# A change to a kernel

A Trainium2 kernel in raw Bass. Each change is traced through the code before it is run; then its result is given, and at the end why.

## The inputs

The reference program's inputs, by name, type and shape:

~~~text
x: float32 [8, 128, 512]
ctx_4096: float32 [8, 128, 512]
mask_Bx1x4096_ff1: float32 [8, 1, 512]
L0_xattn_Wq: float32 [64, 128]
L0_xattn_bq: float32 [64]
L0_xattn_Wk: float32 [64, 128]
L0_xattn_bk: float32 [64]
L0_xattn_Wv: float32 [64, 128]
L0_xattn_bv: float32 [64]
L0_xattn_Wo: float32 [128, 64]
L0_xattn_bo: float32 [128]
L0_ffn_gate_w: float32 [16, 512]
L0_ffn_bias: float32 [16]
L0_ffn_Wg: float32 [16, 256, 512]
L0_ffn_Wu: float32 [16, 256, 512]
L0_ffn_Wd: float32 [16, 512, 256]
L0_ffn_Sg: float32 [256, 512]
L0_ffn_Su: float32 [256, 512]
L0_ffn_Sd: float32 [512, 256]
L1_xattn_Wq: float32 [512, 512]
L1_xattn_bq: float32 [512]
L1_xattn_Wk: float32 [512, 512]
L1_xattn_bk: float32 [512]
L1_ffn_W: float32 [512, 512]
L1_ffn_bias: float32 [512]
L1_ffn_calib_min: float32 [512]
L1_ffn_calib_max: float32 [512]
L2_xattn_Wq: float32 [512, 512]
L2_xattn_Wk: float32 [512, 128]
L2_xattn_Wv: float32 [512, 128]
L2_xattn_Wo: float32 [512, 512]
L2_ffn_A: float32 [8, 16, 512]
L2_ffn_B: float32 [8, 512, 16]
L2_ffn_Wr: float32 [8, 512]
L2_ffn_br: float32 [8]
L3_ffn_gate_w: float32 [512, 8]
L3_ffn_up_w: float32 [512, 1024]
L3_ffn_down_w: float32 [1024, 512]
L3_ffn_fc1_w: float32 [512, 256]
L3_ffn_fc2_w: float32 [256, 512]
L3_ffn_expert_w: float32 [256, 256]
L3_ffn_ln_gamma: float32 [512]
L3_ffn_ln_beta: float32 [512]
~~~

## The kernel

This version passes the check below. Parts that the changes do not touch are left out, as marked.

~~~python
import concourse.bass as bass
from concourse import mybir
from contextlib import ExitStack
F32 = mybir.dt.float32
F32R = mybir.dt.float32r
BF16 = mybir.dt.bfloat16
ALU = mybir.AluOpType
ACT = mybir.ActivationFunctionType
AX = mybir.AxisListType
P = 128
B = 8
D = 512
NC = D // P
T = B * P
# ... lines 15 to 22 left out
        self.nc, self.ctx, self.dram, self.sems = nc, ctx, dram, []
# ... lines 24 to 34 left out
    def sem(self, name):
        self.sems.append(self.nc.alloc_semaphore(name=name))
        return self.sems[-1]
    def prefetch(self, sp, name, sources=None):
# ... lines 39 to 57 left out
def sbuf(nc, scope, name, shape, dt=F32):
    return scope.enter_context(nc.sbuf_tensor(name, shape, dt))
class Norm:
    def __init__(self, core, scope, name, stat=None, mv=None, rs=None):
        self.core = core
# ... lines 63 to 88 left out
    def dve(self, dve, b):
        self.stats(dve, b, self.core.x[:, b, :])
# ... lines 91 to 94 left out
class NormTurned:
    def __init__(self, core, scope, name, hi, lo, bank=0, rows=2):
        self.core, self.hi, self.lo, self.first_bank, self.rows = core, hi, lo, bank, rows
        self.xn = sbuf(core.nc, scope, f"{name}_turn_xn", [P, rows, D])
        self.xn_ready = core.sem(f"{name}_xn_ready")
        self.turned = core.sem(f"{name}_turned")
# ... lines 101 to 106 left out
    def act(self, act, batches=range(B)):
        for b in batches:
            act.wait_ge(self.turned, b + 1)
            act.copy(self.tile(self.hi, b), self.bank(b)).then_inc(self.hi_ready, 1)
# ... lines 111 to 119 left out
    def dve(self, dve, batches=range(B)):
        for b in batches:
            if b >= self.rows:
                dve.wait_ge(self.turned, b - self.rows + 1)
            dve.tensor_scalar(self.xn[:, b % self.rows, :], self.core.x[:, b, :], self.core.mean(b),
                              self.core.rstd(b), ALU.subtract, ALU.mult)\
               .then_inc(self.xn_ready, 1)
            if b >= 1:
                self.rest(dve, b - 1)
            if b == B - 1:
                self.rest(dve, b)
# ... lines 131 to 134 left out
class Weights:
    def __init__(self, core, name, pieces):
        self.core, self.name, self.pieces, self.raw = core, name, pieces, core.raw
# ... lines 138 to 145 left out
    def prefetch(self, sp, sources=None):
        sp.wait_ge(self.lo_ready, len(self.pieces))
        self.core.prefetch(sp, self.name, sources)
    def split_hi(self, act, pieces=None):
        for i in range(len(self.pieces)) if pieces is None else pieces:
# ... lines 151 to 153 left out
            act.copy(hi, self.raw[:, i % 2, 0:src.shape[1]]).then_inc(self.hi_ready, 1)
# ... lines 155 to 190 left out
def l0_attention(core):
    nc, dram, ps = core.nc, core.dram, core.psum
    scale = float(A0_DH) ** -0.5
    with ExitStack() as lay:
# ... lines 195 to 207 left out
        with ExitStack() as part:
# ... lines 209 to 211 left out
            xn = sbuf(nc, part, "a0_xn", [P, 2, D])
# ... lines 213 to 224 left out
            ahead = Ahead(core, part, "a0")
# ... lines 226 to 271 left out
            with nc.Block(no_gpsimd_drain=True) as block:
# ... lines 273 to 296 left out
                def _(pool):
# ... lines 298 to 331 left out
                    ahead.pool(pool)
                @block.scalar
                def _(act):
                    act.wait_ge(first_loaded, 16)
                    act.copy(cols[:, :], first_cols).then_inc(cols_ready, 1)
# ... lines 337 to 358 left out
                    def take_out(u):
# ... lines 360 to 362 left out
                        act.copy(osb[:, u % 2, :], ps[:, V_BANK, :]).then_inc(o_ready, 1)
# ... lines 364 to 386 left out
                def _(dve):
                    def normalise(b):
# ... lines 389 to 391 left out
                        dve.tensor_scalar(xn[:, b % 2, :], core.x[:, b, :], core.mean(b),
# ... lines 393 to 413 left out
                    def values_biased(b):
# ... lines 415 to 418 left out
                        dve.tensor_tensor(
# ... lines 420 to 422 left out
                            bv.rearrange("p (h d) -> p h d", h=A0_HEADS).unsqueeze(1)
                            .broadcast_to([P, A0_WINS, A0_HEADS, A0_DH]),
                            ALU.add).then_inc(v_ready, 1)
                    def divide(u):
# ... lines 427 to 430 left out
                        dve.tensor_tensor(
# ... lines 432 to 434 left out
                            rec[:, :, :].unsqueeze(3).broadcast_to([P, A0_WINS, A0_PER_GROUP, A0_DH]),
# ... lines 436 to 485 left out
                    for b in range(B):
# ... lines 487 to 494 left out
                        ahead.dve(dve, b)
                @block.tensor
                def _(pe):
                    def project(u):
# ... lines 499 to 505 left out
                        pe.matmul(ps[:, K_BANK, :], wk[:, g * P:(g + 1) * P], xn[:, b % 2, :], start=True, stop=True)
                        pe.matmul(ps[:, Q_BANK, :], wq[:, g * P:(g + 1) * P], xn[:, b % 2, :], start=True,
# ... lines 508 to 606 left out
                    turn_back(0)
                    for b in range(B):
                        if b + 1 < B:
# ... lines 610 to 615 stand in the diff
F0_GU = NC * 2 * F0_I
F0_JOBS = 2 * F0_IC
FIRST = 0
F0_PICKS = B * F0_TOPK
F0_TILES = (T * F0_TOPK + F0_E * (P - 1)) // P
F0_BUFS = 3
# ... lines 622 to 629 left out
    core.next = 1 - core.next
    norm = Ahead(core, scope, "second")
    core.next = 1 - core.next
    return norm
def l0_ffn(core):
    nc, dram, ps = core.nc, core.dram, core.psum
    with ExitStack() as lay:
        hi = sbuf(nc, lay, "f0_xn_hi", [P, NC, T], F32R)
        lo = sbuf(nc, lay, "f0_xn_lo", [P, NC, T], F32R)
        turned = NormTurned(core, lay, "f0", hi, lo, bank=4, rows=B)
        ahead = Ahead(core, lay, "f0")
# ... lines 641 to 644 left out
        logit = sbuf(nc, lay, "f0_logit", [F0_E, T])
# ... lines 646 to 651 left out
        before = sbuf(nc, lay, "f0_before", [P, 2 * P], BF16)
        score = sbuf(nc, lay, "f0_score", [P, B, F0_E])
        top = sbuf(nc, lay, "f0_top", [P, B, 8])
# ... lines 655 to 661 stand in the diff
        earlier = sbuf(nc, lay, "f0_earlier", [P, F0_E, F0_E])
        first = sbuf(nc, lay, "f0_first", [P, F0_E])
        ends = sbuf(nc, lay, "f0_ends", [P, F0_E])
        place = sbuf(nc, lay, "f0_place", [P, B, F0_E])
        picked = sbuf(nc, lay, "f0_picked", [P, B, F0_TOPK, F0_E])
# ... lines 667 to 671 left out
        owner_f = sbuf(nc, lay, "f0_owner_f", [P, F0_TILES])
# ... lines 673 to 688 left out
        target = sbuf(nc, lay, "f0_target", [P, F0_TILES], mybir.dt.uint32)
        token_base = sbuf(nc, lay, "f0_token_base", [P, F0_TILES], mybir.dt.uint32)
        token = sbuf(nc, lay, "f0_token", [P, F0_TILES], mybir.dt.uint32)
# ... lines 692 to 694 left out
        with ExitStack() as early:
            dn_hi = sbuf(nc, early, "f0_dn_hi", [P, F0_IC, D], F32R)
            dn_lo = sbuf(nc, early, "f0_dn_lo", [P, F0_IC, D], F32R)
            z_hi = sbuf(nc, early, "f0_z_hi", [P, F0_IC, T], F32R)
            z_lo = sbuf(nc, early, "f0_z_lo", [P, F0_IC, T], F32R)
# ... lines 700 to 706 left out
        sbuf(nc, lay, "f0_gu_end", [P, 2 * P + 2 * P + RAW])
        def flat(w):
# ... lines 709 to 716 stand in the diff
        t_sil, t_z = sil[:, :, 0:F0_I], z[:, :, 0:F0_I]
        t_zt = z[:, :, F0_I:].rearrange("p i (c s) -> p i c s", c=F0_IC)
        loaded = core.sem("f0_gate_loaded")
        rows_stored = core.sem("f0_rows_stored")
# ... lines 721 to 730 left out
        dn_hi_ready, dn_lo_ready = core.sem("f0_dn_hi_ready"), core.sem("f0_dn_lo_ready")
        gu_done = core.sem("f0_gu_done")
# ... lines 733 to 741 stand in the diff
        t_turned = core.sem("f0_t_turned")
        t_x_hi_ready, t_x_lo_ready = core.sem("f0_t_x_hi_ready"), core.sem("f0_t_x_lo_ready")
# ... lines 744 to 746 left out
        t_y_done, t_y_ready = core.sem("f0_t_y_done"), core.sem("f0_t_y_ready")
        Y_BANK, Y_BANKS, PLACE_BANK, LOGITS = 4, 2, 6, 7
        X_BANK, GU_BANK, ZT_BANK, TY_BANK = 0, 2, 4, 6
# ... lines 750 to 754 left out
        a_scale = float(D) ** -0.5
# ... lines 756 to 768 left out
        A_XN = F0_BUFS * F0_IC
# ... lines 770 to 785 left out
        def a_keys(half, m):
            return turned.xn[:, (B - 1 if half == 0 else HB - 1) - m, :]
        with nc.Block(no_gpsimd_drain=True) as block:
            @block.sync
            def _(sp):
                sp.dma_start(gate[:, :, :], dram["f0_gate"]).then_inc(loaded, 16)
                sp.dma_start(bias[:, :], dram["f0_bias"]).then_inc(loaded, 16)
                sp.dma_start(const[:, :], dram["f0_const"]).then_inc(loaded, 16)
# ... lines 794 to 802 stand in the diff
                    new = sp.value_load(opens[0:1, t:t + 1], min_val=0, max_val=1)
                    if t >= F0_BUFS:
                        sp.wait_ge(t_gu_lo_ready, t - F0_BUFS + 1)
                    sp.dma_start(t_gu[:, bass.ds(i, 1), :, :].rearrange("p i c n -> p (i c n)"),
                                 dram["f0_gu"][bass.ds(e, 1)].rearrange("e p n -> p (e n)"), cond=new)\
                      .then_inc(t_gu_loaded[t % F0_BUFS], 16)
                def load_dn(t):
# ... lines 810 to 812 left out
                    sp.dma_start(t_dn[:, t % F0_BUFS, :, :].rearrange("p c n -> p (c n)"),
                                 dram["f0_dn"][bass.ds(e, 1)].rearrange("e p n -> p (e n)"))\
# ... lines 815 to 842 left out
                        sp.dma_start(core.raw[:, 1, 0:src.shape[1]], src).then_inc(cols_prefetched, 16)
                sp.wait_ge(gu_lo_ready, 1)
# ... lines 845 to 854 stand in the diff
                        load_dn(t - 1)
# ... lines 856 to 868 stand in the diff
                    ic, cols = job_place(j)
                    act.wait_ge(gu_done, j + 1)
# ... lines 871 to 874 left out
                    if j == 0:
                        act.copy(flat_dn(dn_hi), dn).then_inc(dn_hi_ready, 1)
                    act.wait_ge(z_ready, j + 1)
                    act.copy(z_hi[:, ic, cols], z[:, j % 2, :]).then_inc(z_hi_ready, 1)
                def tile_x(t):
# ... lines 880 to 882 left out
                    act.copy(t_x_hi[:, t % 2, :, :], ps[:, X_BANK + t % 2, :].rearrange("p (c s) -> p c s", c=NC))\
                       .then_inc(t_x_hi_ready, 1)
                def tile_gu_hi(t):
# ... lines 886 to 889 left out
                    act.copy(t_gu_hi[t % 2], t_gu[:, bass.ds(i, 1), :, :].rearrange("p i c n -> p (i c n)"))\
                       .then_inc(t_gu_hi_ready, 1)
                def tile_silu(t):
                    act.wait_ge(t_gu_done, t + 1)
                    if t >= 2:
                        act.wait_ge(t_z_ready, t - 1)
                    act.activation(t_sil[:, t % 2, :], ps[:, GU_BANK + t % 2, 0:F0_I], ACT.Silu)\
# ... lines 897 to 905 stand in the diff
                def take_keys(n):
                    half, m = divmod(n, KEY_JOBS)
                    act.wait_ge(a_keys_done, n + 1)
                    bank = JOB_BANK + n % 2
                    if m == NC:
                        ins = act.activation(a_row[:, half * HT:(half + 1) * HT], ps[0:1, bank, :], ACT.Identity,
# ... lines 912 to 919 stand in the diff
                def take_rows(b):
                    act.wait_ge(a_turned, b + 1)
                    if b >= 2:
                        act.wait_ge(a_scores_done, b - 1)
                    act.copy(a_xt[:, b % 2, :, :], ps[:, XT_BANK + b % 2, :].rearrange("p (c s) -> p c s", c=NC))\
                       .then_inc(a_xt_ready, 1)
                def exponentials(b):
# ... lines 927 to 929 left out
                    act.activation(a_e[:, b % 2, :], ps[:, S_BANK, 0:P], ACT.Exp, bias=a_negmax[:, b:b + 1],
                                   scale=1.0, accum_out=a_total[:, b:b + 1]).then_inc(a_exp_ready, 1)
                def take_turned(b):
# ... lines 933 to 935 left out
                    act.copy(a_et[:, b % 2, :], ps[:, ET_BANK, 0:P]).then_inc(a_et_ready, 1)
                turned.act(act, range(0, 2))
                act.copy(flat(gu_hi), gu).then_inc(gu_hi_ready, 1)
                act.wait_ge(loaded, 64)
                act.copy(gate_hi[:, :, :], gate[:, :, :]).then_inc(gate_hi_ready, 1)
                turned.act(act, range(2, B))
                for h in range(HALVES):
                    act.wait_ge(logits_done, h + 1)
                    act.copy(logit[:, h * HT:(h + 1) * HT], ps[0:F0_E, LOGITS - h, :]).then_inc(logit_ready, 1)
# ... lines 945 to 978 left out
            def _(pool):
# ... lines 980 to 983 left out
                for j in range(F0_JOBS):
# ... lines 985 to 988 left out
                    if j == 0:
                        pool.wait_ge(dn_hi_ready, 1)
# ... lines 991 to 1008 stand in the diff
                    if t + F0_BUFS < F0_TILES:
                        gather(t + F0_BUFS)
# ... lines 1011 to 1015 left out
                for b in range(A_XN):
                    ahead.scale(pool, b)
                for s in range(B + 1):
                    if s + A_XN < B:
                        ahead.scale(pool, s + A_XN)
# ... lines 1021 to 1024 left out
            def _(dve):
# ... lines 1026 to 1031 left out
                def add(b):
                    dve.wait_ge(y_done, b + 1)
                    dve.tensor_tensor(core.x[:, b, :], ps[:, Y_BANK + b % Y_BANKS, :], core.x[:, b, :],
                                      ALU.add).then_inc(y_added, 1)
                steps = 0
                def after(instruction):
                    nonlocal steps
                    steps += 1
                    instruction.then_inc(step, 1)
                    dve.wait_ge(step, steps)
                def choose():
                    dve.wait_ge(sigmoid_ready, 1)
                    after(dve.tensor_tensor(score[:, :, :], score[:, :, :],
                                            bias[:, :].unsqueeze(1).broadcast_to([P, B, F0_E]), ALU.add))
                    for b in range(B):
                        ins = dve.max(top[:, b, :], score[:, b, :])
                    after(ins)
                    for b in range(B):
                        ins = dve.max_index(top_at[:, b, :], top[:, b, :], score[:, b, :])
                    after(ins)
                    after(dve.tensor_tensor(
                        pick[:, :, :, :], top_at[:, :, 0:F0_TOPK].unsqueeze(3).broadcast_to([P, B, F0_TOPK, F0_E]),
                        expert_no.unsqueeze(1).unsqueeze(1).broadcast_to([P, B, F0_TOPK, F0_E]), ALU.is_equal))
                    dve.memset(chosen[:, B, :], 0.0)
                    with nc.allow_low_precision("a sum of zeros and at most one 1"):
                        dve.tensor_reduce(chosen[:, 0:B, :], pick[:, :, :, :].rearrange("p b k e -> p b e k"),
                                          AX.X, ALU.add).then_inc(chosen_ready, 1)
                def weigh():
# ... lines 1060 to 1067 stand in the diff
                    after(dve.tensor_tensor(more[:, :, :], count.unsqueeze(2).broadcast_to([P, F0_E, B]),
                                            tokens_no.unsqueeze(1).broadcast_to([P, F0_E, B]), ALU.is_gt))
                    after(dve.tensor_reduce(tiles[:, :], more[:, :, :], AX.X, ALU.add))
                    after(dve.tensor_tensor(earlier[:, :, :], lower.rearrange("p (e f) -> p e f", e=F0_E),
                                            tiles[:, :].unsqueeze(1).broadcast_to([P, F0_E, F0_E]), ALU.mult))
                    after(dve.tensor_reduce(first[:, :], earlier[:, :, :], AX.X, ALU.add))
                    dve.tensor_tensor(ends[:, :], first[:, :], tiles[:, :], ALU.add)
                    after(dve.scalar_tensor_tensor(
                        out=place[:, :, :], in0=first[:, :].unsqueeze(1).broadcast_to([P, B, F0_E]),
                        scalar=float(P), in1=ps[:, PLACE_BANK, 0:B * F0_E].rearrange("p (b e) -> p b e", b=B),
                        op0=ALU.mult, op1=ALU.add))
                    dve.tensor_tensor(past[:, :, :], tile_no.unsqueeze(2).broadcast_to([P, F0_TILES, F0_E]),
                                      ends[:, :].unsqueeze(1).broadcast_to([P, F0_TILES, F0_E]), ALU.is_ge)
                    after(dve.tensor_tensor(picked[:, :, :, :], pick[:, :, :, :],
                                            place[:, :, :].unsqueeze(2).broadcast_to([P, B, F0_TOPK, F0_E]),
                                            ALU.mult))
                    dve.tensor_reduce(owner_f[:, :], past[:, :, :], AX.X, ALU.add)
                    after(dve.tensor_reduce(slot[:, :], picked[:, :, :, :].rearrange("p b k e -> p (b k) e"),
                                            AX.X, ALU.add))
                    dve.tensor_scalar(owner[:, :], owner_f[:, :], 1.0, float(F0_E), ALU.add, ALU.min)\
                       .then_inc(owner_ready, 1)
                    after(dve.tensor_scalar(some[:, :], tiles[:, :], 0.0, None, ALU.is_gt))
                    after(dve.tensor_tensor(past_some[:, :, :], past[:, :, :],
                                            some[:, :].unsqueeze(1).broadcast_to([P, F0_TILES, F0_E]), ALU.mult))
# ... lines 1092 to 1102 left out
                def send(b):
                    n = slice(b * F0_TOPK, (b + 1) * F0_TOPK)
                    dve.tensor_tensor(at_row[:, n, :], slot_row[:, n].unsqueeze(2).broadcast_to([P, F0_TOPK, P]),
                                      slot_no.unsqueeze(1).broadcast_to([P, F0_TOPK, P]), ALU.is_equal)
                    after(dve.tensor_tensor(
                        at_tile[:, n, :], slot_tile[:, n].unsqueeze(2).broadcast_to([P, F0_TOPK, F0_TILES]),
                        tile_no.unsqueeze(1).broadcast_to([P, F0_TOPK, F0_TILES]), ALU.is_equal))
                    dve.tensor_scalar(sent[:, n, 0, :], at_tile[:, n, :], row_no, None, ALU.mult)
                    for k in range(F0_TOPK):
                        ins = dve.tensor_scalar(sent[:, b * F0_TOPK + k, 1, :], at_tile[:, b * F0_TOPK + k, :],
                                                float(b * F0_TOPK + k - F0_PICKS), None, ALU.mult)
                    ins.then_inc(sent_ready, 1)
                def tokens():
# ... lines 1116 to 1121 left out
                    after(dve.scalar_tensor_tensor(out=target[:, :], in0=target_f[:, :], scalar=float(T * F0_TOPK),
                                                   in1=unused[:, :], op0=ALU.add, op1=ALU.add))
                    after(dve.tensor_scalar(token_base[:, :], target[:, :], 9, 7, ALU.logical_shift_right,
                                            ALU.logical_shift_left))
                    dve.scalar_tensor_tensor(out=token[:, :], in0=target[:, :], scalar=P - 1, in1=token_base[:, :],
                                             op0=ALU.bitwise_and, op1=ALU.bitwise_or).then_inc(token_ready, 1)
                def tile_gu_lo(t):
                    i = dve.value_load(buffer[0:1, t:t + 1], min_val=0, max_val=F0_BUFS - 1)
                    dve.wait_ge(t_gu_hi_ready, t + 1)
                    dve.tensor_tensor(t_gu_lo[t % 2], t_gu[:, bass.ds(i, 1), :, :].rearrange("p i c n -> p (i c n)"),
# ... lines 1132 to 1143 left out
                def tile_zt(t):
                    dve.wait_ge(t_z_turned, t + 1)
                    if t >= 2:
                        dve.wait_ge(t_y_done, t - 1)
# ... lines 1148 to 1159 stand in the diff
                        dve.wait_ge(t_y_done, F0_TILES)
                    if b >= A_XN:
                        dve.wait_ge(a_turned, b - A_XN + 1)
                    dve.tensor_scalar(a_xn[:, b % A_XN, :], core.x[:, b, :], ahead.mean(b), ahead.rstd(b),
# ... lines 1164 to 1199 left out
                    q_after(dve.tensor_copy(row_scales(core), q_scale[:, :]))
                def join_biases(t):
# ... lines 1202 to 1213 stand in the diff
                    n = t - Q_FROM
                    if 0 <= n < NC:
# ... lines 1216 to 1245 left out
                for t in range(F0_TILES):
                    tile_z(t)
# ... lines 1248 to 1270 stand in the diff
                        maxima(s)
                    if s >= 1:
                        add_attended(s - 1)
            @block.tensor
            def _(pe):
# ... lines 1276 to 1286 left out
                def down():
                    pe.wait_ge(dn_lo_ready, 1)
                    for b in range(B):
                        if b % HB == 0:
                            pe.wait_ge(z_lo_ready, F0_IC * (b // HB + 1))
                        if b >= Y_BANKS:
                            pe.wait_ge(y_added, b - Y_BANKS + 1)
# ... lines 1294 to 1323 left out
                def tokens():
                    for n in range(F0_PICKS):
                        if n % F0_TOPK == 0:
                            pe.wait_ge(sent_ready, n // F0_TOPK + 1)
# ... lines 1328 to 1331 left out
                def tile_turn(t):
                    pe.wait_ge(t_rows_loaded[t % F0_BUFS], 16 * (t // F0_BUFS + 1))
# ... lines 1334 to 1337 left out
                    for c in range(NC):
                        mm = pe.transpose(ps[:, X_BANK + t % 2, c * P:(c + 1) * P],
                                          t_rows[:, t % F0_BUFS, c * P:(c + 1) * P], core.ident[:, :])
# ... lines 1341 to 1362 left out
                def tile_down(t):
                    pe.wait_ge(t_dn_loaded[t % F0_BUFS], 16 * (t // F0_BUFS + 1))
                    pe.wait_ge(t_zt_ready, t + 1)
                    if t >= 2:
                        pe.wait_ge(t_y_ready, t - 1)
                    for c in range(F0_IC):
                        mm = pe.matmul(ps[:, TY_BANK + t % 2, :], t_zt[:, t % 2, c, :], t_dn[:, t % F0_BUFS, c, :],
# ... lines 1370 to 1400 left out
                def turn_rows(b):
# ... lines 1402 to 1404 left out
                    for c in range(NC):
                        mm = pe.transpose(ps[:, XT_BANK + b % 2, c * P:(c + 1) * P],
                                          a_xn[:, b % A_XN, c * P:(c + 1) * P], core.ident[:, :])
# ... lines 1408 to 1425 left out
                def attend(b):
# ... lines 1427 to 1429 left out
                    if b < 2:
                        pe.wait_ge(t_y_ready, F0_TILES - 1 + b)
# ... lines 1432 to 1452 left out
                pe.wait_ge(y_added, B)
# ... lines 1454 to 1476 left out
        core.next = 1 - core.next
def chunked(w):
    return w.rearrange("p c n -> p (c n)")
def l1_ffn(core):
    nc, dram, ps = core.nc, core.dram, core.psum
    with ExitStack() as lay:
# ... lines 1483 to 1488 left out
        xn = sbuf(nc, lay, "f1_xn", [P, B, D])
# ... lines 1490 to 1501 left out
        ahead = Ahead(core, lay, "f1")
# ... lines 1503 to 1513 left out
        with nc.Block(no_gpsimd_drain=True) as block:
# ... lines 1515 to 1519 left out
            def _(pool):
# ... lines 1521 to 1523 left out
                for b in range(B):
# ... lines 1525 to 1533 left out
                    if b >= 1:
                        ahead.scale(pool, b - 1)
                ahead.scale(pool, B - 1)
# ... lines 1537 to 1573 left out
            def _(act):
                act.wait_ge(negmean_ready, 1)
                def centre(b):
                    act.activation(xn[:, b, :], core.x[:, b, :], ACT.Identity, bias=negmean[:, b:b + 1],
# ... lines 1578 to 1580 left out
                for c in range(NC):
                    act.wait_ge(w_turned, c + 1)
                    act.copy(wt[:, c, :].rearrange("p (m n) -> p m n", m=NC), turned_bank(c)).then_inc(wt_ready, 1)
# ... lines 1584 to 1586 left out
                act.copy(row_scale[:, :], ps[:, 2, :]).then_inc(rs_ready, 1)
                def take_product(b):
# ... lines 1589 to 1591 left out
                    act.mul(y[:, b % 3, :], ps[:, 4 + b % 2, :], cs[:, b:b + 1]).then_inc(y_taken, 1)
                for b in range(B):
# ... lines 1594 to 1596 left out
                    act.copy(xt[:, b % 2, :, :], turned_bank(b)).then_inc(xt_ready, 1)
# ... lines 1598 to 1600 left out
            def _(dve):
                steps = 0
                def after(instruction):
                    nonlocal steps
                    steps += 1
                    instruction.then_inc(step, 1)
                    dve.wait_ge(step, steps)
# ... lines 1608 to 1613 left out
                def clip(half):
                    for b in range(half * HB, (half + 1) * HB):
                        dve.wait_ge(centred, b + 1)
                        after(dve.scalar_tensor_tensor(out=xn[:, b, :], in0=xn[:, b, :], scalar=core.rstd(b),
                                                       in1=low, op0=ALU.mult, op1=ALU.max))
                        after(dve.tensor_tensor(xn[:, b, :], xn[:, b, :], high, ALU.min))
                        dve.tensor_reduce(mn[:, b:b + 1], xn[:, b, :], AX.X, ALU.min)
                        ins = dve.tensor_reduce(mxm[:, b:b + 1], xn[:, b, :], AX.X, ALU.max)
# ... lines 1622 to 1634 left out
                def quantise(b):
                    p, one = b % 2, slice(b, b + 1)
                    if b >= 2:
                        dve.wait_ge(xq_ready, b - 1)
                    after(dve.tensor_scalar(xr[:, p, :], xn[:, b, :], cs_inv[:, one], ROUND, ALU.mult, ALU.add))
# ... lines 1640 to 1691 left out
def l2_project(core, q_st, k_st, v):
    nc, dram, ps = core.nc, core.dram, core.psum
    with ExitStack() as part:
        hi = sbuf(nc, part, "a2_xn_hi", [P, NC, T], F32R)
        lo = sbuf(nc, part, "a2_xn_lo", [P, NC, T], F32R)
        turned = NormTurned(core, part, "a2", hi, lo)
# ... lines 1698 to 1729 left out
        def stack_tile(n, i):
            kind, half, m = jobs[n]
            rows = slice(half * HT, (half + 1) * HT)
            return k_st[:, i, rows] if kind == "k" else q_st[:, m * A2_REP + i, rows]
        with nc.Block(no_gpsimd_drain=True) as block:
# ... lines 1735 to 1749 left out
            def _(act):
                def part_of(n):
# ... lines 1752 to 1754 left out
                    act.copy(part_hi[:, n % 2, :], ps[:, 2 + n % 2, :]).then_inc(hi_ready, 1)
# ... lines 1756 to 1817 left out
            def _(pe):
                def project(n):
                    kind, half, m = jobs[n]
# ... lines 1821 to 1831 left out
                def stacks(n):
                    kind = jobs[n][0]
# ... lines 1834 to 1865 left out
def l2_attend(core, q_st, k_st, v):
    nc, dram, ps = core.nc, core.dram, core.psum
    scale = float(A2_DH) ** -0.5
    with ExitStack() as part:
# ... lines 1870 to 1872 left out
        on = sbuf(nc, part, "a2_on", [P, 2, A2_KV, A2_REP, A2_DH])
# ... lines 1874 to 1882 left out
        ahead = Ahead(core, part, "a2")
# ... lines 1884 to 1900 left out
        with nc.Block(no_gpsimd_drain=True) as block:
# ... lines 1902 to 1910 left out
            def _(act):
                def take_out(u):
# ... lines 1913 to 1915 left out
                    act.copy(osb[:, u % 2, :], ps[:, O_BANK + u % 2, :]).then_inc(o_ready, 1)
# ... lines 1917 to 2078 left out
def l2_ffn(core):
    nc, dram, ps = core.nc, core.dram, core.psum
    with ExitStack() as lay:
        hi = sbuf(nc, lay, "f2_xn_hi", [P, NC, T], F32R)
        lo = sbuf(nc, lay, "f2_xn_lo", [P, NC, T], F32R)
        turned = NormTurned(core, lay, "f2", hi, lo)
# ... lines 2085 to 2091 left out
        weight = sbuf(nc, lay, "f2_weight", [P, B, F2_H])
# ... lines 2093 to 2100 left out
        ahead = Ahead(core, lay, "f2")
# ... lines 2102 to 2115 left out
        with nc.Block(no_gpsimd_drain=True) as block:
# ... lines 2117 to 2126 left out
            def _(act):
                def take_low(h):
                    act.wait_ge(low_done, h + 1)
                    act.copy(low[:, rows_of(h)], ps[:, LOW_BANK + h, :]).then_inc(low_ready, 1)
# ... lines 2131 to 2143 left out
                act.activation(weight[:, :, :], weight[:, :, :], ACT.Exp).then_inc(exp_ready, 1)
                take_low(1)
                for h in range(HALVES):
                    act.wait_ge(lt_ready, h + 1)
                    act.copy(lt_hi[:, rows_of(h)], lt[:, rows_of(h)]).then_inc(lt_hi_ready, 1)
# ... lines 2149 to 2190 left out
                def after(instruction):
                    nonlocal steps
                    steps += 1
                    instruction.then_inc(step, 1)
                    dve.wait_ge(step, steps)
# ... lines 2196 to 2230 left out
def l3_attention(core):
    nc, dram, ps = core.nc, core.dram, core.psum
    scale = float(P) ** -0.5
    with ExitStack() as lay:
# ... lines 2235 to 2243 left out
        xn = sbuf(nc, lay, "a3_xn", [P, 2, D])
# ... lines 2245 to 2250 left out
        total = sbuf(nc, lay, "a3_total", [P, A3_JOBS])
        inv = sbuf(nc, lay, "a3_inv", [P, A3_JOBS])
        ahead = Ahead(core, lay, "a3")
# ... lines 2254 to 2265 left out
        with nc.Block(no_gpsimd_drain=True) as block:
# ... lines 2267 to 2285 left out
            def _(act):
                def query_hi(b):
# ... lines 2288 to 2290 left out
                    act.copy(q_hi[:, b % 2, :], xn[:, b % 2, :]).then_inc(q_hi_ready, 1)
                def exp(j):
# ... lines 2293 to 2295 left out
                    act.activation(e[:, j % 2, :], ps[:, S_BANK + j % 2, :], ACT.Exp,
                                   bias=shift[:, j:j + 1], scale=1.0,
                                   accum_out=total[:, j:j + 1]).then_inc(exp_ready, 1)
                def take_turned(j):
# ... lines 2300 to 2302 left out
                    act.copy(columns(et, j), turned_bank(j)).then_inc(et_ready, 1)
# ... lines 2304 to 2314 left out
            def _(dve):
# ... lines 2316 to 2326 left out
                def invert(j):
                    dve.wait_ge(exp_ready, j + 1)
                    dve.reciprocal(inv[:, j:j + 1], total[:, j:j + 1]).then_inc(inv_ready, 1)
# ... lines 2330 to 2402 left out
def l3_ffn(core):
    nc, dram, ps = core.nc, core.dram, core.psum
    with ExitStack() as lay:
        hi = sbuf(nc, lay, "f3_xn_hi", [P, NC, T], F32R)
        lo = sbuf(nc, lay, "f3_xn_lo", [P, NC, T], F32R)
        turned = NormTurned(core, lay, "f3", hi, lo)
# ... lines 2409 to 2424 left out
        top = sbuf(nc, lay, "f3_top", [P, B, F3_E])
# ... lines 2426 to 2464 left out
        with nc.Block() as block:
# ... lines 2466 to 2499 left out
            def _(act):
                def evacuate(n):
                    half, kind, m = jobs[n]
                    if kind == "joined":
                        act.wait_ge(job_done, n + 1)
                        act.copy(routed[0][:, half * F3_LC + m, :], ps[:, JOB_BANK + n % 2, :]).then_inc(hi_ready, 1)
# ... lines 2506 to 2516 left out
                def take_side(b):
# ... lines 2518 to 2521 left out
                    act.mul(side, ps[:, SIDE_BANK + b % 2, :], rw[:, b:b + 1]).then_inc(side_ready, 1)
                act.copy(gate[0][:, :, :], gate_raw).then_inc(gate_hi_ready, 1)
                turned.act(act, range(0, 2))
                act.wait_ge(product_done, 1)
                act.copy(chunked(joined[0][:, :, :]),
# ... lines 2527 to 2530 left out
                for half in range(HALVES):
                    while n < UNTIL[half]:
# ... lines 2533 to 2540 left out
                        if n == PER_HALF - 3:
                            for i in range(HALVES):
                                act.wait_ge(logits_done, i + 1)
                                act.copy(logit[:, i * HT:(i + 1) * HT], ps[0:F3_E, G_BANK + i, :])\
# ... lines 2545 to 2549 left out
            def _(dve):
                def evacuate(n):
                    half, kind, m = jobs[n]
                    if kind == "joined":
# ... lines 2554 to 2584 left out
                def routing():
                    dve.wait_ge(logits_turned, 1)
                    for b in range(B):
                        ins = dve.max(top[:, b, :], ps[:, G_BANK, b * F3_E:(b + 1) * F3_E])
                    ins.then_inc(top_ready, 1)
                    dve.wait_ge(top_ready, 1)
                    dve.tensor_tensor(rw[:, :], top[:, :, 0], top[:, :, 1], ALU.add).then_inc(rw_ready, 1)
# ... lines 2592 to 2614 left out
            def _(pe):
# ... lines 2616 to 2622 left out
                def product(n):
                    half, kind, m = jobs[n]
# ... lines 2625 to 2630 left out
                    for c in range(NC):
                        if kind == "up":
# ... lines 2633 to 2703 left out
def more_layouts(a, out, np):
# ... lines 2705 to 2714 left out
    out["f0_gate"] = a["L0_ffn_gate_w"].T.reshape(NC, P, F0_E).transpose(1, 0, 2)
    out["f0_bias"] = np.broadcast_to(a["L0_ffn_bias"], (P, F0_E))
    tri = np.zeros((F0_E, F0_E), f32)
    tri[np.tril_indices(F0_E, -1)] = 1.0
    out["f0_const"] = np.concatenate([np.broadcast_to(row, (P, row.size)) for row in (
        np.arange(P, dtype=f32), np.arange(F0_TILES, dtype=f32), np.arange(F0_E, dtype=f32),
        P * np.arange(B, dtype=f32), tri.reshape(-1))] + [np.arange(P, dtype=f32)[:, None],
        np.arange(P, dtype=f32)[:, None] + P * (np.arange(F0_TILES, dtype=f32) % 4)], 1)
    out["f0_before"] = np.concatenate([np.triu(np.ones((P, P), f32), 1), np.ones((P, P), f32)], 1)
    halves = a["ctx_4096"].reshape(HALVES, HB, P, D)
    out["ctx_turned"] = np.stack([rows(h.reshape(HT, D).T) for h in halves])
    out["ctx_rows"] = halves.transpose(0, 2, 1, 3).reshape(HALVES, P, HB * D)
    out["a1_wk"], out["a1_wq"] = rows(a["L1_xattn_Wk"]), rows(a["L1_xattn_Wq"])
    out["a1_wk_turned"], out["a1_wq_turned"] = rows(a["L1_xattn_Wk"].T), rows(a["L1_xattn_Wq"].T)
    out["a1_bias"] = np.broadcast_to(np.stack([a["L1_xattn_bq"], a["L1_xattn_bk"]]), (P, 2, D))
    out["f1_w"] = a["L1_ffn_W"].reshape(NC, P, D).transpose(1, 0, 2).reshape(P, NC * D)
    out["f1_cols"] = np.broadcast_to(np.concatenate(
        [a[f"L1_ffn_{key}"] for key in ("calib_min", "calib_max", "bias")]), (P, 3 * D))
    sel_k = np.zeros((A2_KV, A2_DH, 2, A2_PAIRS, 2, A2_SLOT), f32)
    sel_q = np.zeros((2, A2_REP, A2_DH, 2, A2_REP, 2, A2_SLOT), f32)
# ... lines 2735 to 2742 left out
    ones_row = np.zeros((2, A2_SLOT, 1), f32)
# ... lines 2744 to 2747 left out
    out["f2_a"] = rows(np.concatenate([a["L2_ffn_A"].reshape(F2_HR, D), a["L2_ffn_Wr"]]).T)
# ... lines 2749 to 2752 left out
    out["f3_first"] = np.concatenate([rows(a["L3_ffn_fc1_w"].T), rows(a["L3_ffn_expert_w"]),
# ... lines 2754 to 2756 left out
    for name in ("gamma", "beta"):
        out[f"f3_{name}"] = np.broadcast_to(a[f"L3_ffn_ln_{name}"], (P, D))
# ... lines 2759 to 2769 left out
        core = Core(nc, ctx, dram)
# ... lines 2771 to 2776 left out
def laid_out(inputs):
# ... lines 2778 to 2781 left out
    wq = np.zeros((P, A0_GROUPS, A0_PER_GROUP, A0_SLOT), f32)
    wk, cols = np.zeros_like(wq), np.zeros((A0_PER_GROUP, A0_SLOT, A0_COLS), f32)
    for h in range(A0_HEADS):
        g, r = divmod(h, A0_PER_GROUP)
        e = slice(h * A0_DH, (h + 1) * A0_DH)
        for part in range(3):
            rows = slice(part * A0_DH, (part + 1) * A0_DH)
            wq[:, g, r, rows] = a["L0_xattn_Wq"].T[:, e]
            wk[:, g, r, rows] = a["L0_xattn_Wk"].T[:, e]
# ... lines 2791 to 2805 left out
    out["a0_wo"] = a["L0_xattn_Wo"].T
    out["a0_first"] = np.concatenate([wq.reshape(P, -1), wk.reshape(P, -1), a["L0_xattn_Wv"].T,
                                      np.broadcast_to(a["L0_xattn_bv"], (P, A0_DK)), cols], 1)
    more_layouts(a, out, np)
    return {k: np.ascontiguousarray(v) for k, v in out.items()}
def kernel(**inputs):
    import concourse.bacc as bacc
    from concourse.bass_utils import run_bass_kernel_spmd
    nc = bacc.Bacc("TRN2", target_bir_lowering=False, num_devices=1)
    arrays = {f"in_{k}": v for k, v in laid_out(inputs).items()}
# ... lines 2816 to 2823 stand in the diff
~~~

## The check

Each version is built for the chip and then run in the instruction-level simulator with its race detector on. The run must end, and the outputs must be finite and agree with the reference within bounds. A version can fail by a data race, a semaphore race, a deadlock, NaN or inf, wrong values, a read of memory that it has not written, or a refusal by the build. The simulator fills memory that was never written with NaN and refuses most reads of bytes that still belong to an earlier tile.

## Change 1, to the kernel above

~~~diff
--- before.py
+++ after.py
@@ -610,6 +610,7 @@
                             turn_back(b + 1)
                         project_out(b)
 F0_E, F0_TOPK, F0_I = 16, 4, 256
+F0_ROW = 8
 F0_ALL = F0_E + 1
 F0_IC = F0_I // P
 F0_HALF = T // 2
@@ -655,7 +656,9 @@
         top_at = sbuf(nc, lay, "f0_top_at", [P, B, 8], mybir.dt.uint32)
         pick = sbuf(nc, lay, "f0_pick", [P, B, F0_TOPK, F0_E])
         chosen = sbuf(nc, lay, "f0_chosen", [P, B + 1, F0_E], BF16)
-        weight = sbuf(nc, lay, "f0_weight", [P, B, F0_TOPK])
+        choice = sbuf(nc, lay, "f0_choice", [P, B, 2 * F0_TOPK])
+        slot_weight = sbuf(nc, lay, "f0_slot_weight", [P, F0_TILES])
+        matched = sbuf(nc, lay, "f0_matched", [P, F0_TOPK])
         total = sbuf(nc, lay, "f0_total", [P, B])
         more = sbuf(nc, lay, "f0_more", [P, F0_E, B])
         tiles = sbuf(nc, lay, "f0_tiles", [P, F0_E])
@@ -709,8 +712,11 @@
             return w[:, :, :, :].rearrange("p c g i -> p (c g i)")
         t_gu = sbuf(nc, lay, "f0_t_gu", [P, F0_BUFS, NC, 2 * F0_I])
         t_dn = sbuf(nc, lay, "f0_t_dn", [P, F0_BUFS, F0_IC, D])
-        t_y, t_rows = turned.xn[:, 0:F0_BUFS, :], turned.xn[:, F0_BUFS:2 * F0_BUFS, :]
-        picks = [t_gu[:, i, :, :] for i in range(F0_BUFS)]
+        t_y = turned.xn[:, 0:F0_BUFS, :]
+        t_rows = turned.xn[:, :, :].rearrange("p b n -> p (b n)")[:, F0_BUFS * D:F0_BUFS * (2 * D + F0_ROW)]\
+            .rearrange("p (i n) -> p i n", i=F0_BUFS)
+        zeros = turned.xn[:, B - 1, :]
+        others = t_gu[:, 0:2, :, :].rearrange("p i c n -> p (i c) n")
         t_gu_hi = [flat(gu_hi), hi[:, 0:2, :].rearrange("p c t -> p (c t)")]
         t_gu_lo = [flat(gu_lo), lo[:, 0:2, :].rearrange("p c t -> p (c t)")]
         t_x_hi, t_x_lo = (part[:, 2, :].rearrange("p (i c s) -> p i c s", i=2, c=NC) for part in (hi, lo))
@@ -733,9 +739,15 @@
         sil_ready, z_ready = core.sem("f0_sil_ready"), core.sem("f0_z_ready")
         z_hi_ready, z_lo_ready = core.sem("f0_z_hi_ready"), core.sem("f0_z_lo_ready")
         y_done, y_added = core.sem("f0_y_done"), core.sem("f0_y_added")
-        t_stored = [core.sem(f"f0_t_stored_{i}") for i in range(F0_BUFS)]
-        picks_loaded = [core.sem(f"f0_picks_loaded_{b}") for b in range(B)]
-        picks_added = core.sem("f0_picks_added")
+        t_added = [core.sem(f"f0_t_added_{i}") for i in range(2)]
+        choice_ready, zeros_ready, sum_stored = (core.sem(f"f0_{n}") for n in
+                                                 ("choice_ready", "zeros_ready", "sum_stored"))
+        t_weight_ready = core.sem("f0_t_weight_ready")
+        sums_loaded = [core.sem(f"f0_sums_loaded_{b}") for b in range(B)]
+        summed = core.sem("f0_summed")
+        SUM_STORES = 16 * 2 * (B + 1)
+        def added(t):
+            return 16 * (t // 2 + 1)
         t_gu_loaded = [core.sem(f"f0_t_gu_loaded_{i}") for i in range(F0_BUFS)]
         t_dn_loaded = [core.sem(f"f0_t_dn_loaded_{i}") for i in range(F0_BUFS)]
         t_rows_loaded = [core.sem(f"f0_t_rows_loaded_{i}") for i in range(F0_BUFS)]
@@ -794,9 +806,9 @@
                 sp.dma_start(before_f[:, :], dram["f0_before"]).then_inc(loaded, 16)
                 for b in range(B):
                     sp.wait_ge(turned.xn_ready, b + 1)
-                    sp.dma_start(dram["f0_xn_rows"][b * P:(b + 1) * P, :], turned.xn[:, b, :])\
+                    sp.dma_start(dram["f0_xn_rows"][b * P:(b + 1) * P, 0:D], turned.xn[:, b, :])\
                       .then_inc(rows_stored, 16)
-                sp.dma_start(dram["f0_xn_rows"][T:T + P, :], turned.xn[:, 0, :]).then_inc(rows_stored, 16)
+                sp.dma_start(dram["f0_xn_rows"][T:T + P, 0:D], turned.xn[:, 0, :]).then_inc(rows_stored, 16)
                 def load_gu(t):
                     e = sp.value_load(owner[0:1, t:t + 1], min_val=1, max_val=F0_E)
                     i = sp.value_load(buffer[0:1, t:t + 1], min_val=0, max_val=F0_BUFS - 1)
@@ -845,10 +857,21 @@
                 sp.dma_start(core.raw[:, 0, :], dram["a1_wk"]).then_inc(a_w_loaded[0], 16)
                 sp.wait_ge(dn_lo_ready, 1)
                 sp.dma_start(core.raw[:, 1, :], dram["a1_wq"]).then_inc(a_w_loaded[1], 16)
+                sp.wait_ge(choice_ready, 2)
+                sp.dma_start(dram["f0_xn_rows"][0:T, D:].rearrange("(b p) n -> p b n", p=P), choice[:, :, :])\
+                  .then_inc(rows_stored, 16)
+                sp.dma_start(dram["f0_xn_rows"][T:T + P, D:], choice[:, 0, :]).then_inc(rows_stored, 16)
                 sp.wait_ge(owner_ready, 3)
                 for t in range(F0_BUFS):
                     load_gu(t)
                     load_dn(t)
+                sp.wait_ge(zeros_ready, 1)
+                for b in range(B + 1):
+                    sp.dma_start(dram["f0_sum_1"][b * P:(b + 1) * P, :], zeros).then_inc(sum_stored, 16)
+                for b in range(B):
+                    sp.wait_ge(y_added, b + 1)
+                    sp.dma_start(dram["f0_sum_0"][b * P:(b + 1) * P, :], core.x[:, b, :]).then_inc(sum_stored, 16)
+                sp.dma_start(dram["f0_sum_0"][T:T + P, :], core.x[:, 0, :]).then_inc(sum_stored, 16)
                 for t in range(F0_BUFS, F0_TILES):
                     load_gu(t)
                     if t > F0_BUFS:
@@ -856,13 +879,12 @@
                     load_piece(t)
                 load_dn(F0_TILES - 1)
                 sp.wait_ge(cols_prefetched, 16)
-                for i in range(F0_BUFS):
-                    sp.wait_ge(t_stored[i], 16 * len(range(i, F0_TILES, F0_BUFS)))
+                sp.wait_ge(sum_stored, SUM_STORES)
+                for t in (F0_TILES - 2, F0_TILES - 1):
+                    sp.wait_ge(t_added[t % 2], added(t))
                 for b in range(B):
-                    if b >= len(picks):
-                        sp.wait_ge(picks_added, F0_TOPK * (b - len(picks) + 1))
-                    sp.dma_start(picks[b % len(picks)], dram["f0_picks"][b].rearrange("k p n -> p k n"))\
-                      .then_inc(picks_loaded[b], 16)
+                    sp.dma_start(core.x[:, b, :], dram["f0_sum_0"][b * P:(b + 1) * P, :]).then_inc(sums_loaded[b], 16)
+                    sp.dma_start(others[:, b, :], dram["f0_sum_1"][b * P:(b + 1) * P, :]).then_inc(sums_loaded[b], 16)
             @block.scalar
             def _(act):
                 def job(j):
@@ -897,9 +919,11 @@
                        .then_inc(t_sil_ready, 1)
                 def tile_y(t):
                     act.wait_ge(t_y_done, t + 1)
+                    act.wait_ge(t_weight_ready, t + 1)
                     if t >= F0_BUFS:
-                        act.wait_ge(t_stored[t % F0_BUFS], 16 * (t // F0_BUFS))
-                    act.copy(t_y[:, t % F0_BUFS, :], ps[:, TY_BANK + t % 2, :]).then_inc(t_y_ready, 1)
+                        act.wait_ge(t_added[(t - F0_BUFS) % 2], added(t - F0_BUFS))
+                    act.mul(t_y[:, t % F0_BUFS, :], ps[:, TY_BANK + t % 2, :], slot_weight[:, t:t + 1])\
+                       .then_inc(t_y_ready, 1)
                 def take_joined(c):
                     act.wait_ge(a_joined_done, c + 1)
                     act.copy(a_joined[:, c, :], ps[:, c, :]).then_inc(a_joined_ready, 1)
@@ -912,8 +936,8 @@
                                              bias=a_vec[0:1, 2 * NC:], scale=1.0)
                     else:
                         if half == 1 and m == 0:
-                            for i in range(F0_BUFS):
-                                act.wait_ge(t_stored[i], 16 * len(range(i, F0_TILES, F0_BUFS)))
+                            for t in (F0_TILES - 2, F0_TILES - 1):
+                                act.wait_ge(t_added[t % 2], added(t))
                         ins = act.activation(a_keys(half, m), ps[:, bank, :], ACT.Identity,
                                              bias=a_vec[:, NC + m:NC + m + 1], scale=a_scale)
                     ins.then_inc(a_keys_ready, 1)
@@ -991,18 +1015,27 @@
                         pool.tensor_tensor(flat_dn(dn_lo), dn, flat_dn(dn_hi).bitcast(F32),
                                            ALU.subtract).then_inc(dn_lo_ready, 1)
                 pool.wait_ge(rows_stored, 16 * (B + 1))
+                pool.wait_ge(turned.turned, B)
+                pool.memset(zeros, 0.0).then_inc(zeros_ready, 1)
+                pool.wait_ge(rows_stored, 16 * (B + 3))
                 pool.wait_ge(token_ready, 1)
                 def gather(t):
                     if t >= F0_BUFS:
                         pool.wait_ge(t_turned, t - F0_BUFS + 1)
+                        pool.wait_ge(t_weight_ready, t - F0_BUFS + 1)
                     pool.indirect_dma_start(t_rows[:, t % F0_BUFS, :], None, dram["f0_xn_rows"],
                                             bass.IndirectOffsetOnAxis(ap=token[:, t:t + 1], axis=0))\
                         .then_inc(t_rows_loaded[t % F0_BUFS], 16)
                 def scatter(t):
                     pool.wait_ge(t_y_ready, t + 1)
-                    pool.indirect_dma_start(dram["f0_picks_flat"],
-                                            bass.IndirectOffsetOnAxis(ap=target[:, t:t + 1], axis=0),
-                                            t_y[:, t % F0_BUFS, :], None).then_inc(t_stored[t % F0_BUFS], 16)
+                    if t == 0:
+                        pool.wait_ge(sum_stored, SUM_STORES)
+                    if t >= 2:
+                        pool.wait_ge(t_added[t % 2], added(t - 2))
+                    pool.indirect_dma_start(dram[f"f0_sum_{t % 2}"],
+                                            bass.IndirectOffsetOnAxis(ap=token[:, t:t + 1], axis=0),
+                                            t_y[:, t % F0_BUFS, :], None, compute_op=ALU.add)\
+                        .then_inc(t_added[t % 2], 16)
                 for t in range(F0_BUFS):
                     gather(t)
                 for t in range(F0_TILES):
@@ -1060,8 +1093,10 @@
                     after(dve.tensor_reduce(total[:, :], top[:, :, 0:F0_TOPK], AX.X, ALU.add))
                     after(dve.tensor_scalar(total[:, :], total[:, :], 1e-20, None, ALU.add))
                     after(dve.reciprocal(total[:, :], total[:, :]))
-                    after(dve.tensor_tensor(weight[:, :, :], top[:, :, 0:F0_TOPK],
-                                            total[:, :].unsqueeze(2).broadcast_to([P, B, F0_TOPK]), ALU.mult))
+                    dve.tensor_copy(choice[:, :, 0:F0_TOPK], top_at[:, :, 0:F0_TOPK]).then_inc(choice_ready, 1)
+                    dve.tensor_tensor(choice[:, :, F0_TOPK:], top[:, :, 0:F0_TOPK],
+                                      total[:, :].unsqueeze(2).broadcast_to([P, B, F0_TOPK]), ALU.mult)\
+                       .then_inc(choice_ready, 1)
                 def put():
                     dve.wait_ge(placed, 1)
                     count = ps[:, PLACE_BANK, B * F0_E:(B + 1) * F0_E]
@@ -1148,12 +1183,17 @@
                     dve.tensor_copy(t_zt[:, t % 2, :, :],
                                     ps[:, ZT_BANK + t % 2, 0:F0_I].rearrange("p (c s) -> p c s", c=F0_IC))\
                        .then_inc(t_zt_ready, 1)
-                def add_pick(b, k):
-                    if k:
-                        dve.wait_ge(picks_added, F0_TOPK * b + k)
-                    dve.scalar_tensor_tensor(out=core.x[:, b, :], in0=picks[b % len(picks)][:, k, :],
-                                             scalar=weight[:, b, k:k + 1], in1=core.x[:, b, :],
-                                             op0=ALU.mult, op1=ALU.add).then_inc(picks_added, 1)
+                def add_sums(b):
+                    dve.wait_ge(sums_loaded[b], 32)
+                    dve.tensor_tensor(core.x[:, b, :], core.x[:, b, :], others[:, b, :], ALU.add).then_inc(summed, 1)
+                    dve.wait_ge(summed, b + 1)
+                    ahead.dve(dve, b)
+                def tile_weight(t):
+                    dve.wait_ge(t_rows_loaded[t % F0_BUFS], 16 * (t // F0_BUFS + 1))
+                    row = t_rows[:, t % F0_BUFS, :]
+                    dve.scalar_tensor_tensor(out=matched[:, :], in0=row[:, D:D + F0_TOPK], scalar=owner_f[:, t:t + 1],
+                                             in1=row[:, D + F0_TOPK:], op0=ALU.is_equal, op1=ALU.mult,
+                                             accum_out=slot_weight[:, t:t + 1]).then_inc(t_weight_ready, 1)
                 def rows(b):
                     dve.wait_ge(ahead.rstd_ready, b + 1)
                     if b == 0:
@@ -1202,12 +1242,13 @@
                     n = t - BIASES_FROM
                     if n == 0:
                         dve.wait_ge(a_bias_loaded, 16)
+                        dve.wait_ge(sum_stored, SUM_STORES)
                     if n in (0, NC):
                         dve.wait_ge(a_turned_loaded[n // NC], 32)
                     if 0 <= n <= 2 * NC:
                         i, c = divmod(n, NC)
                         one = a_turned_w[:, i, c, :] if i < 2 else a_bias[:, 0, :]
-                        dve.scalar_tensor_tensor(out=turned.xn[:, B - 1, :], in0=one, scalar=a_scale,
+                        dve.scalar_tensor_tensor(out=zeros, in0=one, scalar=a_scale,
                                                  in1=a_bias[:, min(i, 1), :], op0=ALU.mult, op1=ALU.mult,
                                                  accum_out=a_vec[:, n:n + 1]).then_inc(a_vec_ready, 1)
                 def quantise_weights(t):
@@ -1248,23 +1289,18 @@
                     if t + 1 < F0_TILES:
                         tile_x_lo(t + 1)
                     tile_zt(t)
+                    tile_weight(t)
                     if t + 2 < F0_TILES:
                         tile_gu_lo(t + 2)
                     join_biases(t)
                     quantise_weights(t)
-                def all_picks(b):
-                    dve.wait_ge(picks_loaded[b], 16)
-                    for k in range(F0_TOPK):
-                        add_pick(b, k)
-                    dve.wait_ge(picks_added, F0_TOPK * (b + 1))
-                    ahead.dve(dve, b)
-                all_picks(0)
+                add_sums(0)
                 for b in range(1, A_XN):
-                    all_picks(b)
+                    add_sums(b)
                     rows(b - 1)
                 for s in range(B + 1):
                     if s + A_XN < B:
-                        all_picks(s + A_XN)
+                        add_sums(s + A_XN)
                     if s + A_XN - 1 < B:
                         rows(s + A_XN - 1)
                     if s < B:
@@ -2816,8 +2852,8 @@
     dram = {k[3:]: nc.dram_tensor(k, v.shape, mybir.dt.from_np(v.dtype), kind="ExternalInput").ap()
             for k, v in arrays.items()}
     dram["out"] = nc.dram_tensor("out", (B, P, D), F32, kind="ExternalOutput").ap()
-    dram["f0_xn_rows"] = nc.dram_tensor("f0_xn_rows", (T + P, D), F32, kind="Internal").ap()
-    dram["f0_picks_flat"] = nc.dram_tensor("f0_picks", (T * F0_TOPK + 4 * P, D), F32, kind="Internal").ap()
-    dram["f0_picks"] = dram["f0_picks_flat"][0:T * F0_TOPK, :].rearrange("(b k p) n -> b k p n", k=F0_TOPK, p=P)
+    dram["f0_xn_rows"] = nc.dram_tensor("f0_xn_rows", (T + P, D + F0_ROW), F32, kind="Internal").ap()
+    for i in range(2):
+        dram[f"f0_sum_{i}"] = nc.dram_tensor(f"f0_sum_{i}", (T + P, D), F32, kind="Internal").ap()
     build(nc, dram)
     return run_bass_kernel_spmd(nc, [arrays], core_ids=[0]).results[0]["out"]
~~~

### Trace

1. The hunks in order.
- `F0_ROW = 8`: a DRAM row gains eight floats.
- SBUF: `weight` goes; `choice` [P,8,8], `slot_weight` [P,47], `matched` [P,4] come.
- Views: `t_rows` becomes three slots of 520 floats inside `turned.xn`; `zeros` is row 7; `others` is `t_gu[:, 0:2]` as eight rows of 512.
- Semaphores: `t_added[2]`, `choice_ready`, `zeros_ready`, `sum_stored`, `t_weight_ready`, `sums_loaded[8]`, `summed`; `t_stored`, `picks_loaded`, `picks_added` go.
- sync: row stores go to columns 0:D; two `choice` stores on `rows_stored`; 18 stores on `sum_stored`; final loads from both sums.
- scalar: `tile_y` scales by `slot_weight`; waits move to `t_added`.
- gpsimd: `zeros` memset, second wait on `rows_stored`, accumulating scatter.
- vector: `choice` filled, `add_sums`, `tile_weight`, `join_biases` waits for the stores.
- DRAM: `f0_xn_rows` widened, `f0_sum_0`, `f0_sum_1` replace the picks.

2. Space and shapes. `choice` is 256 bytes, `slot_weight` 188, `matched` 16, against 128 removed: growth of 332 bytes per partition, small. F0_TILES = (4096 + 16·127)//128 = 47. The `t_rows` slice is flat 1536 to 3·(1024+8) = 3096, length 1560 = 3·520, which splits into three. `zeros` is flat 3584 to 4096, so there is no overlap with `t_rows` or with `t_y` (0 to 1536). `others`: (i c) = 2·4 = 8, n = 512. Shapes agree.

3. Does the gathered tail have a writer? Columns D to 520 of rows 0 to 1023 come from the `choice` store rearranged to (p b n), and rows 1024 to 1151 from `choice[:, 0, :]`. `choice` columns 0:4 come from the `tensor_copy` of `top_at`, columns 4:8 from the multiply. Both increment `choice_ready`, and sync waits for 2. The gathers follow `pool.wait_ge(rows_stored, 16 * (B + 3))`, 176, the full total of 11 stores. That closes never-written reads.

4. Are the weights right? `owner_f` counts the experts whose end is at or before the tile, 0 to 16; `owner` is that plus one, clamped, since row 0 is the shared expert. `top_at` is 0 to 15, so equality with `owner_f[:, t:t+1]` picks the matching choice. `accum_out` gives that choice's normalised weight. Target b·512 + k·128 + p becomes token b·128 + p; an unused slot at 4096 + 128·(t%4) + p becomes 1024 + p, a pad row that the final loads from the sums do not read. One expert owns a tile and a token picks it once, so indices within one scatter are unique, as the Trainium skill's DMA page demands for accumulation.

5. Scatter order. `scatter(0)` waits `sum_stored` for 16·2·9 = 288, and sync issues 9 + 9 stores: equal. `scatter(2)` waits `t_added[0]` for added(0) = 16; `scatter(46)` waits for added(44) = 368. Each accumulation therefore starts after the previous one on its sum has landed. The last: even tiles number 24, added(46) = 384; odd tiles 23, added(45) = 368. Both agree, and sync waits for both before the loads.

6. Slot reuse. `gather(t+3)` waits `t_turned` and `t_weight_ready` for t+1, so PE and DVE are finished with the slot. `tile_y(3)` waits `t_added[0]` for 16, the scatter of tile 0, before overwriting `t_y` slot 0. `tile_weight(t)` waits `t_rows_loaded` for its slot. Closed.

7. The end of the tiles. Could the loads into `core.x` and `others` hit live data? `sum_stored` at 288 ends reads of `core.x`, and `y_added` precedes those stores. `t_added` for tiles 45 and 46 implies `t_y_ready` and so all earlier uses of `t_gu`. `add_sums(b)` waits 32 on its own semaphore, the full count for its two loads. Key rows 4 to 6 now overlap slot tails (slot 1's tail is 2568 to 2576, in row 5); `tile_y(46)` waits `t_weight_ready` for 47, but the ACT order of `take_keys` is left out, so this stays undecided.

8. Deadlock? Sync waits `choice_ready`, then `owner_ready`, loads three tiles, then `zeros_ready` and `y_added`. Pool's memset waits for the nine row stores and `turned.turned`, behind Pool's earlier waits. `tile_weight(t)` needs `gather(t)`, which precedes `scatter(t)`. No cycle shows in the printed lines.

9. The first pool wait. Before the change, `pool.wait_ge(rows_stored, 16 * (B + 1))`, 144, was the total of all nine stores. Now sync adds two more 16s to the same semaphore, so 144 is a partial count out of 176. Can the late two be in flight at that wait? Sync issues them after `gu_lo_ready`, `dn_lo_ready` and `sp.wait_ge(choice_ready, 2)`. None of those printed waits is on `rows_stored`. `choice_ready` comes from DVE's `weigh`, whose printed inputs are scores and totals. `dn_lo_ready` comes from Pool at j == 0, before Pool's own wait. So nothing printed makes the nine stores complete before the two are issued, nor makes the two wait until Pool has passed 144.

10. Does the shared sync queue order them? The Trainium skill's DMA page says completion is not FIFO per issuing engine, and that when DMAs in flight share a semaphore, a partial threshold may be passed by a later DMA's early increments. Numbers: seven row stores (112) plus both `choice` stores (32) make 144 while the store of row b = 7 and the pad store are still open. Pool then runs `pool.memset(zeros, 0.0)` over row 7, which the b = 7 store may still be reading. `turned.turned` at B covers PE's reads of that row, not the store's.

11. Is a later line a cure? The wait for 176 comes after the memset, and `zeros_ready` is waited by sync after the `choice` stores are issued, so it does not hold them back. Lines left out in the sync block could hold a wait on `rows_stored`; the printed code gives no sign of one. The wait for 144 can be met by different sets of increments.

12. Weighing. Arithmetic, counts, accumulation order and slot reuse close. The open fault is the partial wait at 144, structural on every schedule since nothing orders the two late increments with it; the overwrite of row 7 is its consequence and would do harm on a chip only on bad timing. The key-row overlap is merely possible. The forecast is that the race detector reports the `rows_stored` wait as a semaphore race.

Verdict before the run: it fails with a semaphore race (chance of passing: 20 in 100).

### Result

The version failed with a semaphore race.

~~~text
SemaphoreRace: Pool (I-6673) waits for semaphore $109 f0_rows_stored >= 144, which can be met by SP (I-2293) (incremented it to 16), SP (I-2295) (incremented it to 32), SP (I-2297) (incremented it to 48), SP (I-2299) (incremented it to 64), SP (I-2301) (incremented it to 80), SP (I-2303) (incremented it to 96), SP (I-2305) (incremented it to 112), SP (I-2307) (incremented it to 128), SP (I-2308) (incremented it to 144) and also by SP (I-2297) (incremented it to 48), SP (I-2299) (incremented it to 64), SP (I-2301) (incremented it to 80), SP (I-2303) (incremented it to 96), SP (I-2305) (incremented it to 112), SP (I-2307) (incremented it to 128), SP (I-2308) (incremented it to 144), SP (I-2314) (incremented it to 160), SP (I-2315) (incremented it to 176): on hardware the wait may pass after either.
~~~

## Trying a fix

Step 9 found this: I-6673 is Pool's wait for 144, whose second set in the message drops I-2293 and I-2295 and takes I-2314 and I-2315, the `choice` stores. Those two must be ordered after the nine row stores; a sync wait before them does it.

~~~diff
--- before.py
+++ after.py
@@ -858,4 +858,5 @@
                 sp.wait_ge(dn_lo_ready, 1)
                 sp.dma_start(core.raw[:, 1, :], dram["a1_wq"]).then_inc(a_w_loaded[1], 16)
+                sp.wait_ge(rows_stored, 16 * (B + 1))
                 sp.wait_ge(choice_ready, 2)
                 sp.dma_start(dram["f0_xn_rows"][0:T, D:].rearrange("(b p) n -> p b n", p=P), choice[:, :, :])\
~~~

Sync issues the two late stores only after all nine increments of 16 have landed, so 144 has one set of increments and 176 stays the full total. No deadlock comes with it, because the nine stores stand earlier in sync's own order. No space or semaphore is added. The remaining risk is a fault hidden behind this one, chiefly the key rows over the slot tails of step 7; the unprinted order of `take_keys` likely covers it. Chance of passing: 80 in 100.

The patched version passed the check.

The run confirms that ordering the `choice` stores after the nine row stores removes the race, with no deadlock and no hidden fault in the simulator; the patched version was not run on a chip. The patch cures the fault. It also adds an order that the fault did not call for: sync's later loads and stores stand behind that wait too. The forecast's "must be ordered after the nine row stores" is stricter than the rule, since an order after Pool's wait for 144 would also be safe. A semaphore of their own for the `choice` stores would avoid the added order; Pool's wait for 176 would then have to become a wait on that semaphore. The forecast's cover by `take_keys` is a guess at left-out lines.

## Why change 1 failed

The rule is that an increment which a wait did not count is safe when it is ordered after that wait, or after the increments that the wait counted; the two late increments were ordered after neither. The Trainium skill's DMA page backs it: DMAs in flight on one semaphore can let a threshold pass early. Before the change, nine stores were the whole count.

A chip could be harmed (not run). The ordering on that page is per engine: with 16 engines, eight at 11 increments and eight at 7 give 144 with row 7 still open on the slow ones, while `pool.memset(zeros, 0.0)` overwrites it.

The trace in hindsight. The forecast was right. Step 9 decided it.

Step 10 has a false example: "seven row stores (112) plus both `choice` stores (32) make 144 while the store of row b = 7 and the pad store are still open". These stores spread over 16 engines, and by the DMA page each engine's increment lands after its earlier writes, so both `choice` stores complete only after row 7 has landed. A possible mix is 8·11 + 8·7 = 144.

Step 11 left unseen sync lines open, and the message settles that none orders the pair. Step 7's key-row overlap, resting on left-out lines, stands in the patched version too; the simulator accepted it there.

To carry over. When DMAs are added to a semaphore that already has a full-count wait, check that its threshold is the new whole total, or that the added DMAs cannot be issued until that wait has passed or the increments it counts have all landed.
